# A change to a kernel

A Trainium2 kernel in raw Bass. Each change is traced through the code before it is run; then its result is given, and at the end why.

## The inputs

The reference program's inputs, by name, type and shape:

~~~text
dense_ctx: float32 [2048, 16]
ids: int32 [2048, 39]
tbl_0: float32 [1000, 32]
tbl_1: float32 [125000, 32]
tbl_2: float32 [12500, 32]
tbl_3: float32 [1250, 32]
tbl_4: float32 [1000, 32]
tbl_5: float32 [1250, 32]
tbl_6: float32 [125000, 32]
tbl_7: float32 [125000, 32]
tbl_8: float32 [1250, 32]
tbl_9: float32 [1250, 32]
tbl_10: float32 [1000, 32]
tbl_11: float32 [125000, 32]
tbl_12: float32 [1250, 32]
tbl_13: float32 [1000, 32]
tbl_14: float32 [125000, 32]
tbl_15: float32 [125000, 32]
tbl_16: float32 [1000, 32]
tbl_17: float32 [125000, 32]
tbl_18: float32 [1250, 32]
tbl_19: float32 [12500, 32]
tbl_20: float32 [1250, 32]
tbl_21: float32 [1250, 32]
tbl_22: float32 [1250, 32]
tbl_23: float32 [12500, 32]
tbl_24: float32 [12500, 32]
tbl_25: float32 [1250, 32]
tbl_26: float32 [1000, 32]
tbl_27: float32 [1250, 32]
tbl_28: float32 [1000, 32]
tbl_29: float32 [1000, 32]
tbl_30: float32 [12500, 32]
tbl_31: float32 [1250, 32]
tbl_32: float32 [12500, 32]
tbl_33: float32 [1250, 32]
tbl_34: float32 [1000, 32]
tbl_35: float32 [1000, 32]
tbl_36: float32 [1000, 32]
tbl_37: float32 [1250, 32]
tbl_38: float32 [1250, 32]
W_top1: float32 [208, 512]
b_top1: float32 [512]
W_top2: float32 [512, 256]
b_top2: float32 [256]
W_top3: float32 [256, 1]
L0_rec_W1: float32 [1521, 128]
L0_rec_W2: float32 [2496, 128]
~~~

## The kernel

This version passes the check below.

~~~python
from contextlib import ExitStack
import concourse.bass as bass
from concourse import mybir
F32 = mybir.dt.float32
BF16 = mybir.dt.bfloat16
I16 = mybir.dt.int16
I32 = mybir.dt.int32
ALU = mybir.AluOpType
ACT = mybir.ActivationFunctionType
P = 128
F = 39
D = 32
Q = 4
HID = 64
HALF_HID = HID // 2
FIN1 = 64
CONV2 = 128
B = 2048
TILES = B // P
CHUNKS = 2 * TILES
PAIRS = TILES // 2
PLACES = 32
HALF = PLACES // 2
SAMPLES = HALF * Q
SLICE = HALF * D
COLS = Q * SLICE
THIRDS = 3
ROWS = THIRDS * F
PRODUCTS = [(0, 4), (0, 1), (0, 2), (1, 2), (0, 3), (1, 3), (2, 3)]
STEPS = len(PRODUCTS)
LAST = STEPS - 1
W1T = -(-F * F // P)
W1LAST = F * F - (W1T - 1) * P
FH = -(-F // 2)
SLOT = 32
TOP = F - SLOT
F1A = -(-F // 4)
F1B = -(-TOP // 4)
F1 = F1A + F1B
GS = HID + F
GM = 2 * F
GROUPS = [3, 3, 2]
SPREAD = 2 * sum(GROUPS[:2])
DENSE = 16
PARTS = [slice(0, 19), slice(19, 32), slice(32, F)]
HOT = [26, 28, 29, 34, 35, 36]
N_HOT = len(HOT)
HOT_ROWS = 1000
HOT_P = 125
HOT_C = HOT_ROWS // HOT_P
HOT_TILES = TILES - 1
HOT_IDS = HOT_TILES * P
BANK_TILES = 5
HOT_BANKS = HOT_TILES // BANK_TILES
HOT_PLACE = [0, 1, 0, 1, 2, 1][:N_HOT]
HOT_DONE = [N_HOT - HOT_PLACE[::-1].index(u) for u in range(2)]
T1 = 512
T2 = 256
ROTATION = [(0, 0, 0), (1, 2, 5), (4, 10, 12), (15, 19, 18)]
LEFT, = set(range(1, F // 2 + 1)) - {min((ROTATION[v][g] - ROTATION[u][g]) % F, (ROTATION[u][g] - ROTATION[v][g]) % F)
                                     for u, v in PRODUCTS if v < 4 for g in range(THIRDS)}
ROTATION.append((0, LEFT))
COPIES = len(ROTATION)
AGAIN = max(r for rs in ROTATION for r in rs)
XROWS = F + AGAIN
BANKS = 2
PAIR = [(0, 2), (1, 3)]
RING = 4
AHEAD = 3
NEMB = 2
COPY_USES = [[t for t, uv in enumerate(PRODUCTS) if u in uv] for u in range(COPIES)]
LOAD_ORDER = sorted(range(COPIES), key=lambda u: COPY_USES[u][0])
def since(count, first):
    return count >= first
def build(nc, dense, ids, hot_ids, hot_rows, tables, W_top1, b_top1, W_top2, b_top2, W_top3, W1, W2,
          fold_c, to_columns_c, to_samples_c, xt, hot_t, y_out):
    with ExitStack() as ctx:
        def sb(name, shape, dt):
            return ctx.enter_context(nc.sbuf_tensor(name, shape, dt))
        def sem(name):
            return ctx.enter_context(nc.semaphore(name))
        ids_tile = [sb(f"ids_tile{u}", [P, F], I32) for u in range(2)]
        emb = [sb(f"emb{u}", [P, F * D], F32) for u in range(NEMB)]
        turned = sb("turned", [P, 2, PLACES, GS], F32)
        gst = [turned[:, u] for u in range(2)]
        copies = sb("copies", [P, 2 * COPIES - 1, COLS], F32)
        x_copy = [[copies[0:ROWS, 4 * s + u if u < 4 else 8, :] for s in range(2 if u < 4 else 1)] for u in range(COPIES)]
        blocks = sb("blocks", [P, 2 * RING, SLICE], F32)
        xdiag = sb("xdiag", [P, HALF, GM], F32)
        arena = sb("arena", [P, (FH + F1) * 2 * P], F32)
        gram2 = arena[:, 0:FH * 2 * P].rearrange("p (h b) -> p h b", h=FH)
        gram1 = arena[:, FH * 2 * P:].rearrange("p (h b) -> p h b", h=F1)
        w_fin2 = sb("w_fin2", [P, FH, CONV2], F32)
        w_fin1 = sb("w_fin1", [P, F1, FIN1], F32)
        w_swapped = sb("w_swapped", [P, F1B, FIN1], F32)
        w_pairs = sb("w_pairs", [P, STEPS, HID + HALF_HID], F32)
        hid_high = sb("hid_high", [P, 512], F32)
        to_columns = sb("to_columns", [P, P], F32)
        to_samples = sb("to_samples", [P, P], F32)
        fin_half = sb("fin_half", [FIN1, P], F32)
        z_conv2 = sb("z_conv2", [P, P], F32)
        z_rest = sb("z_rest", [FIN1 + DENSE, P], F32)
        dense_rows = sb("dense_rows", [P, TILES // 4, P], F32)
        wt1a = sb("wt1a", [CONV2, T1], F32)
        wt1b = sb("wt1b", [FIN1 + DENSE, T1], F32)
        wt2 = sb("wt2", [P, T1 // P, T2], F32)
        act1 = sb("act1", [P, T1 // P, P], F32)
        act2 = sb("act2", [P, T2 // P, P], F32)
        dense_in = hid_high[:, 0:TILES * DENSE].rearrange("p (t c) -> p t c", t=TILES)
        wt3 = sb("wt3", [P, T2 // P], F32)
        bias1 = sb("bias1", [P, T1 // P], F32)
        bias2 = sb("bias2", [P, T2 // P], F32)
        y_col = sb("y_col", [P, TILES], F32)
        y_row = sb("y_row", [TILES, P], F32)
        looked_up = sb("looked_up", [P, HOT_TILES, N_HOT, D], F32)
        row_number = sb("row_number", [P, HOT_C], F32)
        n_fold = W1T * STEPS * P // 2
        n_w1p = W1T * 3 * HID // 2
        fold = arena[:, 0:n_fold].bitcast(BF16).rearrange("p (t c) -> p t c", t=W1T)
        w1_parts = arena[:, n_fold:n_fold + n_w1p].bitcast(BF16).rearrange("p (s t k) -> p s t k", s=3, t=W1T)
        o = n_fold + n_w1p
        w1_in = arena[:, o:o + W1T * HID].rearrange("p (t k) -> p t k", t=W1T)
        w1_rem = arena[:, o + W1T * HID:o + 2 * W1T * HID].rearrange("p (t k) -> p t k", t=W1T)
        o_end = o + 2 * W1T * HID
        part = N_HOT * HOT_C * D
        words = turned[:, :, :, :].rearrange("p u r f -> p (u r f)")
        hot_table = words[0:HOT_P, 0:3 * part].rearrange("p (s n) -> p s n", s=3)
        upper = words[0:HOT_P, 0:3 * part].bitcast(BF16).rearrange("p (s n c d h) -> p s n c d h", s=3, n=N_HOT, c=HOT_C, h=2)
        upper = upper[:, :, :, :, :, 1]
        some = blocks[:, :, :].rearrange("p a b -> p (a b)").bitcast(I16)
        rest = words[:, 3 * part:].bitcast(I16)
        hot_index = [(some if n < 4 else rest)[0:HOT_P, n % 4 * HOT_IDS:(n % 4 + 1) * HOT_IDS] for n in range(N_HOT)]
        ones_places = [copies[0:HOT_P, 0:4, :].rearrange("p a b -> p (a b)"),
                       copies[0:HOT_P, 4:8, :].rearrange("p a b -> p (a b)"), arena[0:HOT_P, :]]
        hot_ones = [ones_places[n].bitcast(BF16)[:, 0:HOT_C * HOT_IDS].rearrange("p (c n) -> p c n", c=HOT_C)
                    for n in HOT_PLACE]
        hot_in = act2[0:N_HOT * TILES, 0, :].bitcast(I32)
        hot_narrow = act2[0:N_HOT * TILES, 1, :].bitcast(I16)[:, 0:P]
        hot_sum = act1[:, :, :].rearrange("p a b -> p (a b)")[:, 0:HOT_TILES * D].rearrange(
            "p (b t d) -> p b t d", b=HOT_BANKS, d=D)
        hidden = ctx.enter_context(nc.psum_tensor("hidden", [P, 2, BANKS, 512], F32))
        sums = ctx.enter_context(nc.psum_tensor("sums", [P, 4, 512], F32))
        gram = sums[:, 0:2, :]
        fin = sums[:, 2, :]
        misc = sums[:, 3, :]
        fin_conv2 = fin[:, 0:P]
        fin_final1 = fin[:, P:2 * P]
        outs2 = fin[:, 2 * P:4 * P].rearrange("p (m b) -> p m b", m=T2 // P)
        outs1 = misc[:, :].rearrange("p (m b) -> p m b", m=T1 // P)
        ids_loaded = [sem(f"ids_loaded{u}") for u in range(2)]
        gathered = [[sem(f"gathered{u}_{s}") for s in range(len(PARTS))] for u in range(NEMB)]
        consts_loaded = sem("consts_loaded")
        hot_in_loaded = sem("hot_in_loaded")
        hot_cast = sem("hot_cast")
        hot_stored = sem("hot_stored")
        hot_loaded = sem("hot_loaded")
        hot_index_loaded = [sem(f"hot_index_loaded{n}") for n in range(N_HOT)]
        hot_split = sem("hot_split")
        ones_ready = sem("ones_ready")
        hot_summed = sem("hot_summed")
        hot_copied = sem("hot_copied")
        hot_added = sem("hot_added")
        hot_ready = sem("hot_ready")
        placed = sem("placed")
        fold_loaded = sem("fold_loaded")
        w1_loaded = sem("w1_loaded")
        fin_loaded = sem("fin_loaded")
        fin_weights = sem("fin_weights")
        mlp_loaded = sem("mlp_loaded")
        zeroed = sem("zeroed")
        w1_split = sem("w1_split")
        w_folded = sem("w_folded")
        w_ready = sem("w_ready")
        cleared = sem("cleared")
        dense_turned = sem("dense_turned")
        dense_ready = sem("dense_ready")
        xt_ready = sem("xt_ready")
        spilled = [sem(f"spilled{u}") for u in range(2)]
        copied = [[sem(f"copied{u}_{s}") for s in range(len(x_copy[u]))] for u in range(COPIES)]
        multiplied = sem("multiplied")
        hid_pairs = sem("hid_pairs")
        hid_sorted = sem("hid_sorted")
        hid_turned = sem("hid_turned")
        xdiag_ready = sem("xdiag_ready")
        gram_filled = sem("gram_filled")
        gram_out = sem("gram_out")
        gram2_out = sem("gram2_out")
        fin_done = sem("fin_done")
        fin_half_out = sem("fin_half_out")
        fin_out = sem("fin_out")
        l1_done = sem("l1_done")
        l1_act = sem("l1_act")
        l2_done = sem("l2_done")
        l2_act = sem("l2_act")
        y_done = sem("y_done")
        y_copied = sem("y_copied")
        y_turned = sem("y_turned")
        y_ready = sem("y_ready")
        stored = sem("stored")
        def hot_banks(n):
            place = hidden[:, :, :, :].rearrange("p u b c -> p (u b) c") if n % 2 else sums
            return place[:, 0:HOT_BANKS, 0:BANK_TILES * 3 * D].rearrange("p b (t s d) -> p b t s d", s=3, d=D)
        ids_t = ids.rearrange("(t p) f -> t p f", p=P)
        block = ctx.enter_context(nc.Block())
        SPILLS = 2 * (len(PARTS) + 1)
        N_GROUPS = len(GROUPS)
        PAIRS_A_CHUNK = STEPS * BANKS
        def pairs_done(chunk, t, bank):
            return PAIRS_A_CHUNK * chunk + BANKS * t + bank + 1
        def gram_places(k, chunk, j):
            n = GROUPS[j] * Q
            col = k % 2 * HALF * Q + 2 * sum(GROUPS[:j]) * Q + k // 2 * P
            group = hidden[:, j] if chunk == CHUNKS - 1 and j < 2 else gram
            return slice(col, col + 2 * n), group[:, :, 0:n * F].rearrange("p u (b i) -> p i u b", i=F)
        def gathers(tile, s):
            part = PARTS[s]
            each = len([f for f in range(part.start, part.stop) if f not in HOT])
            return each * (tile // 2 + 1) + (part.stop - part.start - each if tile % 2 == 0 else 0)
        def loads_done(u, tile, k):
            return 16 * len(ROTATION[u]) * (tile + 1 if len(x_copy[u]) == 2 else 2 * tile + k + 1)
        @block.sync
        def _(sp):
            sp.dma_start(ids_tile[0][:, :], ids_t[0]).then_inc(ids_loaded[0], 16)
            sp.dma_start(hot_in, hot_ids.rearrange("n (t p) -> (n t) p", p=P)).then_inc(hot_in_loaded, 16)
            sp.wait_ge(zeroed, 1)
            sp.wait_ge(hot_cast, 1)
            sp.dma_start(hot_t.rearrange("n (t p) -> (n t) p", p=P), hot_narrow).then_inc(hot_stored, 16)
            sp.wait_ge(hot_stored, 16)
            for n in range(N_HOT):
                sp.dma_start(hot_index[n], hot_t[n, P:].partition_broadcast(HOT_P)).then_inc(hot_index_loaded[n], 16)
                if n == 0:
                    w1_hid = W1[0:(W1T - 1) * P, 0:HID].rearrange("(t p) k -> p t k", p=P)
                    sp.dma_start(w1_in[:, 0:W1T - 1, :], w1_hid).then_inc(w1_loaded, 16)
                    sp.dma_start(w1_in[0:W1LAST, W1T - 1, :], W1[(W1T - 1) * P:F * F, 0:HID]).then_inc(w1_loaded, 16)
            sp.dma_start(ids_tile[1][:, :], ids_t[1]).then_inc(ids_loaded[1], 16)
            sp.wait_ge(zeroed, 4)
            sp.dma_start(w_fin2[:, 0:FH - 1, :],
                         W2[0:(FH - 1) * P, :].rearrange("(h p) n -> p h n", p=P)).then_inc(fin_loaded, 16)
            sp.dma_start(w_fin2[0:HID, FH - 1, :], W2[(FH - 1) * P:F * HID, :]).then_inc(fin_loaded, 16)
            w1_fin = W1[:, HID:HID + FIN1].rearrange("(i j) k -> j i k", j=F)
            for c in range(4):
                rows = slice(c * SLOT, (c + 1) * SLOT)
                top = slice(c * SLOT, c * SLOT + TOP)
                n = len(range(c, F, 4))
                n_top = len(range(c, TOP, 4))
                sp.dma_start(w_fin1[rows, 0:n, :], w1_fin[0:SLOT, c::4, :]).then_inc(fin_loaded, 16)
                sp.dma_start(w_fin1[top, F1A:F1A + n_top, :],
                             w1_fin[SLOT:F, SLOT + c::4, :]).then_inc(fin_loaded, 16)
                sp.dma_start(w_swapped[rows, 0:n_top, :],
                             w1_fin[SLOT + c::4, 0:SLOT, :].rearrange("i j k -> j i k")).then_inc(fin_loaded, 16)
            with nc.allow_non_contiguous_dma(reason="a few hundred words"):
                sp.dma_start(wt3[:, :], W_top3.rearrange("(m p) n -> p (m n)", p=P)).then_inc(mlp_loaded, 16)
                sp.dma_start(bias1[:, :], b_top1.rearrange("(m p) -> p m", p=P)).then_inc(mlp_loaded, 16)
                sp.dma_start(bias2[:, :], b_top2.rearrange("(m p) -> p m", p=P)).then_inc(mlp_loaded, 16)
            sp.dma_start(wt1a[:, :], W_top1[FIN1:FIN1 + CONV2, :]).then_inc(mlp_loaded, 16)
            sp.dma_start(wt1b[0:FIN1, :], W_top1[0:FIN1, :]).then_inc(mlp_loaded, 16)
            sp.dma_start(wt1b[FIN1:FIN1 + DENSE, :],
                         W_top1[FIN1 + CONV2:FIN1 + CONV2 + DENSE, :]).then_inc(mlp_loaded, 16)
            sp.dma_start(wt2[:, :, :], W_top2.rearrange("(m p) n -> p m n", p=P)).then_inc(mlp_loaded, 16)
            def spill(p, u):
                tile = 2 * p + u
                if since(tile, 2):
                    for v in range(COPIES):
                        for k in range(2):
                            if k or len(x_copy[v]) == 2:
                                sp.wait_ge(copied[v][k % len(x_copy[v])], loads_done(v, tile - 2, k))
                for s, part in enumerate(PARTS):
                    sp.wait_ge(gathered[u][s], 16 * gathers(tile, s))
                    if tile and s == 1:
                        sp.wait_ge(placed, tile)
                    runs = [(part.start, part.stop, part.start)]
                    if s == 0:
                        runs.append((0, AGAIN, F))
                    for first, end, row in runs:
                        for h in range(2):
                            sp.dma_start(
                                xt[u, row:row + end - first, h, :].rearrange("f (s d) -> s f d", d=D),
                                emb[u][h::2, first * D:end * D].rearrange("s (f d) -> s f d", d=D),
                            ).then_inc(spilled[u], 16)
            def load_copies(p, u, k):
                chunk = 4 * p + 2 * u + k
                if k == 0:
                    sp.wait_ge(spilled[u], 16 * SPILLS * (p + 1))
                for v in LOAD_ORDER:
                    ahead = len(x_copy[v])
                    if since(chunk, ahead):
                        sp.wait_ge(multiplied, pairs_done(chunk - ahead, COPY_USES[v][-1], BANKS - 1))
                    elif v == 4:
                        sp.wait_ge(cleared, 3)
                    else:
                        sp.wait_ge(hot_summed, HOT_DONE[chunk])
                    for g, r in enumerate(ROTATION[v]):
                        sp.dma_start(x_copy[v][k % ahead][g::THIRDS, :],
                                     xt[u, r:r + F, k, :]).then_inc(copied[v][k % ahead], 16)
            def next_ids(p, u):
                sp.wait_ge(gathered[u][len(PARTS) - 1], 16 * gathers(2 * p + u, len(PARTS) - 1))
                sp.dma_start(ids_tile[u][:, :], ids_t[bass.ds(2 * p + 2 + u, 1)].rearrange("o p f -> (o p) f")
                             ).then_inc(ids_loaded[u], 16)
            def pair_body(p, last_pair):
                for u in range(2):
                    spill(p, u)
                    if not last_pair:
                        next_ids(p, u)
                    for k in range(2):
                        load_copies(p, u, k)
            pair_body(0, False)
            for p in range(1, PAIRS - 1):
                pair_body(p, False)
            pair_body(PAIRS - 1, True)
            sp.wait_ge(y_ready, 1)
            sp.dma_start(y_out.rearrange("(t p) c -> t (p c)", p=P), y_row[:, :]).then_inc(stored, 16)
            sp.wait_ge(stored, 16)
        @block.gpsimd
        def _(pool):
            def look_up(u, first=False):
                for f in range(F):
                    if f in HOT and not first:
                        continue
                    s = [part.start <= f < part.stop for part in PARTS].index(True)
                    pool.indirect_dma_start(
                        out=emb[u][:, f * D:(f + 1) * D], out_offset=None, in_=tables[f],
                        in_offset=bass.IndirectOffsetOnAxis(ap=ids_tile[u][:, f:f + 1], axis=0),
                    ).then_inc(gathered[u][s], 16)
            for u in range(2):
                pool.wait_ge(ids_loaded[u], 16)
                look_up(u, u == 0)
            for p in range(PAIRS - 1):
                for u in range(2):
                    pool.wait_ge(ids_loaded[u], 16 * (p + 2))
                    pool.wait_ge(xt_ready, 2 * p + u + 1)
                    pool.wait_ge(spilled[u], 16 * SPILLS * (p + 1))
                    look_up(u)
        @block.tensor
        def _(pe):
            def hidden_step(k, chunk, t):
                if t == 0 and since(chunk, 2):
                    pe.wait_ge(hid_turned, 2 * chunk - 2)
                for bank in range(BANKS):
                    pe.wait_ge(multiplied, pairs_done(chunk, t, bank))
                    for c in range(2):
                        at = 2 * ((PAIRS_A_CHUNK * k + BANKS * t + bank) % RING) + c
                        mm = nc.tensor.matmul(hidden[64 * c:64 * c + 64, k % 2, bank, :],
                                              w_pairs[0:ROWS, t, bank * HALF_HID:bank * HALF_HID + HID],
                                              blocks[0:ROWS, at, :], start=(t == 0), stop=(t == LAST))
                    mm.then_inc(hid_pairs, 1)
            def gram_group(k, chunk, j):
                if j == 0:
                    pe.wait_ge(hid_turned, 2 * chunk + 2)
                if j in (0, 2):
                    pe.wait_ge(xdiag_ready, 2 * chunk + 1 + j // 2)
                group = N_GROUPS * chunk + j
                into = gram
                if chunk == CHUNKS - 1 and j < 2:
                    into = hidden[:, j]
                elif chunk == CHUNKS - 1:
                    pe.wait_ge(gram_out, N_GROUPS * chunk)
                elif since(group, 1):
                    pe.wait_ge(gram_out, group)
                for r in range(2 * GROUPS[j]):
                    place = 2 * sum(GROUPS[:j]) + r
                    for half in range(2):
                        rows = slice(64 * half, 64 * half + 64)
                        mm = nc.tensor.matmul(into[0:GS, half, r * GM:(r + 1) * GM],
                                              gst[k // 2][rows, 2 * place + k % 2, 0:GS],
                                              xdiag[rows, place, :], start=True, stop=True)
                mm.then_inc(gram_filled, 1)
            def final_sums(tile, u, j):
                if j == 0:
                    pe.wait_ge(gram_out, 2 * N_GROUPS * (tile + 1))
                    if tile == TILES - 1:
                        pe.wait_ge(gram2_out, N_GROUPS)
                    if since(tile, 1):
                        pe.wait_ge(fin_out, 3 * tile)
                        pe.wait_ge(l2_act, tile)
                cols = slice(u * P, (u + 1) * P)
                n_all = FH + F1
                for n in range(n_all * j // 3, n_all * (j + 1) // 3):
                    if n < FH:
                        mm = nc.tensor.matmul(fin_conv2, w_fin2[:, n, :], gram2[:, n, cols],
                                              start=(n == 0), stop=(n == FH - 1))
                    else:
                        h = n - FH
                        c = h % 2
                        mm = nc.tensor.matmul(fin_final1[64 * c:64 * c + 64, :], w_fin1[:, h, :],
                                              gram1[:, h, cols], start=(h < 2), stop=(h >= F1 - 2))
                if j == 2:
                    mm.then_inc(fin_done, 1)
            def layer1(tile):
                pe.wait_ge(fin_out, 3 * (tile + 1))
                if since(tile, 1):
                    pe.wait_ge(y_copied, tile)
                for m in range(T1 // P):
                    nc.tensor.matmul(outs1[:, m, :], wt1a[:, m * P:(m + 1) * P], z_conv2[:, :], start=True, stop=False)
                    mm = nc.tensor.matmul(outs1[:, m, :], wt1b[:, m * P:(m + 1) * P], z_rest[:, :],
                                          start=False, stop=True)
                mm.then_inc(l1_done, 1)
            def layer2(tile):
                pe.wait_ge(l1_act, tile + 1)
                for m in range(T2 // P):
                    for c in range(T1 // P):
                        mm = nc.tensor.matmul(outs2[:, m, :], wt2[:, c, m * P:(m + 1) * P], act1[:, c, :],
                                              start=(c == 0), stop=(c == T1 // P - 1))
                mm.then_inc(l2_done, 1)
            def layer3(tile):
                pe.wait_ge(l2_act, tile + 1)
                for c in range(T2 // P):
                    mm = nc.tensor.matmul(misc[:, 0:1], act2[:, c, :], wt3[:, c:c + 1],
                                          start=(c == 0), stop=(c == T2 // P - 1))
                mm.then_inc(y_done, 1)
            def fold_weights():
                pe.wait_ge(w1_split, 5)
                pe.wait_ge(fold_loaded, 16)
                for m in range(STEPS):
                    for s in range(3):
                        for r in range(W1T):
                            mm = nc.tensor.matmul(misc[:, m * HID:(m + 1) * HID], fold[:, r, m * P:(m + 1) * P],
                                                  w1_parts[:, s, r, :], start=(s == 0 and r == 0),
                                                  stop=(s == 2 and r == W1T - 1))
                mm.then_inc(w_folded, 1)
            def look_up(n):
                if n == 1:
                    pe.wait_ge(dense_ready, 1)
                if n >= 2:
                    pe.wait_ge(hot_ready, n - 1)
                if n == 0:
                    pe.wait_ge(hot_split, 2)
                pe.wait_ge(ones_ready, HOT_C * (n + 1))
                banks = hot_banks(n)
                for t in range(HOT_TILES):
                    for c in range(HOT_C):
                        mm = nc.tensor.matmul(banks[:, t // BANK_TILES, t % BANK_TILES], hot_ones[n][:, c, t * P:(t + 1) * P],
                                              upper[:, :, n, c, :], start=(c == 0), stop=(c == HOT_C - 1))
                mm.then_inc(hot_summed, 1)
            pe.wait_ge(consts_loaded, 48)
            for t in range(TILES):
                mm = nc.tensor.matmul(hidden[0:DENSE, t // 8, t // 4 % 2, (t % 4) * P:(t % 4 + 1) * P],
                                      dense_in[:, t, :], to_columns[:, :], start=True, stop=True)
            mm.then_inc(dense_turned, 1)
            for n in range(N_HOT):
                if n == 3:
                    fold_weights()
                look_up(n)
            pe.wait_ge(hot_ready, N_HOT)
            pe.wait_ge(w_ready, 2)
            def pair_body(p, first):
                for k in range(4):
                    chunk = 4 * p + k
                    for t in range(STEPS):
                        hidden_step(k, chunk, t)
                        if t in (2, 4, 6):
                            j = t // 2 - 1
                            if k or not first:
                                gram_group((k - 1) % 4, chunk - 1, j)
                            if k == 1 and not first:
                                final_sums(2 * p - 1, 1, j)
                            if k == 3:
                                if first and j == 0:
                                    pe.wait_ge(fin_weights, 1)
                                final_sums(2 * p, 0, j)
                        if not first:
                            tile = 2 * p - 2 + k // 2
                            if k % 2 == 0 and t == 4:
                                layer1(tile)
                            if k % 2 == 0 and t == 6:
                                layer2(tile)
                            if k % 2 and t == 2:
                                layer3(tile)
            pair_body(0, True)
            pe.wait_ge(mlp_loaded, 16 * 7)
            for p in range(1, PAIRS):
                pair_body(p, False)
            gram_group(3, CHUNKS - 1, 0)
            gram_group(3, CHUNKS - 1, 1)
            layer1(TILES - 2)
            gram_group(3, CHUNKS - 1, 2)
            layer2(TILES - 2)
            layer3(TILES - 2)
            for j in range(3):
                final_sums(TILES - 1, 1, j)
            for layer in (layer1, layer2, layer3):
                layer(TILES - 1)
            pe.wait_ge(y_copied, TILES)
            nc.tensor.matmul(fin[0:TILES, 0:P], y_col[:, :], to_samples[:, :], start=True, stop=True).then_inc(y_turned, 1)
        @block.scalar
        def _(act):
            def sort_hidden(k, chunk):
                if since(chunk, 1):
                    act.wait_ge(hid_turned, 2 * chunk - 1)
                for bank in range(BANKS):
                    act.wait_ge(hid_pairs, pairs_done(chunk, LAST, bank))
                    for c in range(2):
                        q, other = 2 * c + bank, 2 * c + 1 - bank
                        op = nc.scalar.activation(hid_high[32 * q:32 * q + 32, :],
                                                  hidden[32 * other:32 * other + 32, k % 2, bank, :], ACT.Copy)
                op.then_inc(hid_sorted, 1)
                act.wait_ge(hid_sorted, 2 * chunk + 1)
                for q in (1, 3):
                    rows = slice(32 * q, 32 * q + 32)
                    op = nc.scalar.activation(hidden[rows, k % 2, 0, :], hidden[rows, k % 2, 1, :], ACT.Copy)
                op.then_inc(hid_sorted, 1)
            def place(tile):
                rows = emb[tile % 2][:, :].rearrange("p (f d) -> p f d", d=D)
                for n in range(N_HOT):
                    if n and HOT[n] == HOT[n - 1] + 1:
                        continue
                    end = next(m for m in range(n + 1, N_HOT + 1) if m == N_HOT or HOT[m] != HOT[n] + m - n)
                    op = nc.scalar.activation(rows[:, HOT[n]:HOT[n] + end - n, :], looked_up[:, tile - 1, n:end, :], ACT.Copy)
                op.then_inc(placed, 1)
            def spread_x(k, tile, chunk, part):
                places = slice(0, SPREAD) if part == 0 else slice(SPREAD, HALF)
                if part == 0 and k % 2 == 0:
                    act.wait_ge(xt_ready, tile + 1)
                    if tile + 2 < TILES:
                        act.wait_ge(spilled[tile % 2], 16 * SPILLS * (tile // 2 + 1))
                        place(tile + 2)
                if since(chunk, 1):
                    act.wait_ge(gram_filled, N_GROUPS * (chunk - 1) + 2 + part)
                for q in range(Q):
                    rows = slice(32 * q, 32 * q + 32)
                    op = nc.scalar.activation(
                        xdiag[rows, places, q % 2 * F:(q % 2 + 1) * F],
                        gst[k // 2][rows, 2 * places.start + k % 2:2 * places.stop:2, HID:GS], ACT.Copy)
                op.then_inc(xdiag_ready, 1)
            def gram_copy(k, tile, chunk, j):
                act.wait_ge(gram_filled, N_GROUPS * chunk + j + 1)
                if k % 2 == 0 and j == 0 and since(tile, 2):
                    act.wait_ge(fin_done, tile - 1)
                cols, g = gram_places(k, chunk, j)
                def copy(out, i, rows, last_copy=False):
                    op = nc.scalar.activation(out[:, :, cols].rearrange("p h (u b) -> p h u b", u=2), g[rows, i], ACT.Copy)
                    if last_copy:
                        op.then_inc(gram_out, 1)
                if chunk < CHUNKS - 1:
                    copy(gram2[0:HID, :], slice(0, F, 2), slice(0, HID))
                    copy(gram2[HID:P, 0:FH - 1], slice(1, F, 2), slice(0, HID))
                for c in range(4):
                    rows = slice(c * SLOT, (c + 1) * SLOT)
                    copy(gram1[rows, 0:len(range(c, F, 4))], slice(c, F, 4), slice(HID, HID + SLOT))
                    rows = slice(c * SLOT, c * SLOT + TOP)
                    copy(gram1[rows, F1A:F1A + len(range(c, TOP, 4))], slice(SLOT + c, F, 4),
                         slice(HID + SLOT, GS), last_copy=(c == 3))
            def fin_half_copy(tile):
                act.wait_ge(fin_done, tile + 1)
                nc.scalar.activation(fin_half[:, :], fin_final1[64:128, :], ACT.Copy).then_inc(fin_half_out, 1)
            def relu1(tile):
                act.wait_ge(l1_done, tile + 1)
                for m in range(T1 // P):
                    op = nc.scalar.activation(act1[:, m, :], outs1[:, m, :], ACT.Relu, bias=bias1[:, m:m + 1])
                op.then_inc(l1_act, 1)
            def relu2(tile):
                act.wait_ge(l2_done, tile + 1)
                for m in range(T2 // P):
                    op = nc.scalar.activation(act2[:, m, :], outs2[:, m, :], ACT.Relu, bias=bias2[:, m:m + 1])
                op.then_inc(l2_act, 1)
            def pair_body(p, first):
                for k in range(4):
                    chunk, tile, done = 4 * p + k, 2 * p + k // 2, 2 * p - 2 + k // 2
                    for t in range(STEPS):
                        if k % 2 == 0 and not first:
                            if t == 0:
                                fin_half_copy(done)
                            if t == 5:
                                relu1(done)
                        if t == LAST:
                            sort_hidden(k, chunk)
                            if chunk == CHUNKS - 1:
                                fin_half_copy(TILES - 2)
                        if t in (2, 4, 6) and (k or not first):
                            gram_copy((k - 1) % 4, 2 * p + (k - 1) // 2, chunk - 1, t // 2 - 1)
                        if t in (4, 6):
                            spread_x(k, tile, chunk, t // 2 - 2)
                        if k % 2 == 0 and not first and t == LAST:
                            relu2(done)
            act.dma_start(row_number[:, :], hot_rows).then_inc(hot_loaded, 16)
            for n, f in enumerate(HOT):
                act.dma_start(hot_table[:, 0, n * HOT_C * D:(n + 1) * HOT_C * D],
                              tables[f].rearrange("(p c) d -> p (c d)", c=HOT_C)).then_inc(hot_loaded, 16)
            act.dma_start(to_columns[:, :], to_columns_c).then_inc(consts_loaded, 16)
            act.dma_start(to_samples[:, :], to_samples_c).then_inc(consts_loaded, 16)
            act.dma_start(dense_in, dense.rearrange("(t p) c -> p t c", p=P)).then_inc(consts_loaded, 16)
            act.wait_ge(hot_index_loaded[1], 16)
            act.dma_start(fold, fold_c).then_inc(fold_loaded, 16)
            act.wait_ge(dense_turned, 1)
            for c in range(4):
                op = nc.scalar.activation(
                    dense_rows[32 * c:32 * c + DENSE, :, :].rearrange("p (a b) n -> p a b n", a=2),
                    hidden[0:DENSE, :, :, c * P:(c + 1) * P], ACT.Copy)
            op.then_inc(dense_ready, 1)
            for n in range(N_HOT):
                act.wait_ge(hot_summed, n + 1)
                if n:
                    act.wait_ge(hot_ready, n)
                nc.scalar.activation(hot_sum, hot_banks(n)[:, :, :, 2, :], ACT.Copy).then_inc(hot_copied, 1)
            act.wait_ge(hot_ready, N_HOT)
            place(1)
            act.wait_ge(cleared, 3)
            pair_body(0, True)
            act.wait_ge(mlp_loaded, 16 * 7)
            for p in range(1, PAIRS):
                pair_body(p, False)
            gram_copy(3, TILES - 1, CHUNKS - 1, 0)
            gram_copy(3, TILES - 1, CHUNKS - 1, 1)
            relu1(TILES - 2)
            gram_copy(3, TILES - 1, CHUNKS - 1, 2)
            relu2(TILES - 2)
            fin_half_copy(TILES - 1)
            relu1(TILES - 1)
            relu2(TILES - 1)
        @block.vector
        def _(dve):
            def turn_x(p, u):
                tile = 2 * p + u
                for s, part in enumerate(PARTS):
                    dve.wait_ge(gathered[u][s], 16 * gathers(tile, s))
                if tile:
                    dve.wait_ge(placed, tile)
                if since(tile, 2):
                    dve.wait_ge(gram_filled, 2 * N_GROUPS * (tile - 1))
                nc.vector.transpose(gst[u][:, :, HID:GS].rearrange("p r f -> p f r"),
                                    emb[u][:, :].rearrange("p (f d) -> p f d", d=D)).then_inc(xt_ready, 1)
            def two_slices(tile, bank):
                return tile[:, :].rearrange("p (c b n) -> p c b n", c=2, b=BANKS)[:, :, bank, :]
            def multiply(p, k, t):
                chunk = 4 * p + k
                u, v = PRODUCTS[t]
                for w in (u, v):
                    if COPY_USES[w][0] == t:
                        dve.wait_ge(copied[w][k % len(x_copy[w])], loads_done(w, 2 * p + k // 2, k % 2))
                for bank in range(BANKS):
                    n = PAIRS_A_CHUNK * k + BANKS * t + bank
                    if since(chunk, 1) or n >= RING:
                        dve.wait_ge(hid_pairs, pairs_done(chunk, t, bank) - RING)
                    at = 2 * (n % RING)
                    a, b = x_copy[u][k % len(x_copy[u])], x_copy[v][k % len(x_copy[v])]
                    if chunk >= CHUNKS - 2:
                        op = nc.vector.tensor_tensor(blocks[0:ROWS, at:at + 2, :], two_slices(a, bank),
                                                     two_slices(b, bank), ALU.mult)
                    else:
                        for c, q in enumerate(PAIR[bank]):
                            cols = slice(q * SLICE, (q + 1) * SLICE)
                            op = nc.vector.tensor_tensor(blocks[0:ROWS, at + c, :], a[:, cols], b[:, cols], ALU.mult)
                    op.then_inc(multiplied, 1)
            def copy_gram2(j):
                dve.wait_ge(gram_filled, N_GROUPS * (CHUNKS - 1) + j + 1)
                cols, g = gram_places(3, CHUNKS - 1, j)
                nc.vector.tensor_copy(gram2[0:HID, :, cols].rearrange("p h (u b) -> p h u b", u=2), g[0:HID, 0:F:2])
                nc.vector.tensor_copy(gram2[HID:P, 0:FH - 1, cols].rearrange("p h (u b) -> p h u b", u=2),
                                      g[0:HID, 1:F:2]).then_inc(gram2_out, 1)
            def turn_hidden(k, chunk):
                for high in (1, 0):
                    dve.wait_ge(hid_sorted, 2 * chunk + 2 - high)
                    if high and since(chunk, 4):
                        dve.wait_ge(gram_filled, N_GROUPS * (chunk - 3))
                    source = hid_high[:, :] if high else hidden[:, k % 2, 0, :]
                    nc.vector.transpose(gst[k // 2][:, k % 2::2, high * HALF_HID:high * HALF_HID + HALF_HID],
                                        source.rearrange("p (r d) -> p r d", d=D)).then_inc(hid_turned, 1)
            def final_copy(tile):
                dve.wait_ge(fin_half_out, tile + 1)
                nc.vector.tensor_tensor(z_rest[0:FIN1, :], fin_final1[0:FIN1, :], fin_half[:, :],
                                        ALU.add).then_inc(fin_out, 1)
                nc.vector.tensor_scalar(z_conv2[:, :], fin_conv2, 1.0, None, ALU.mult).then_inc(fin_out, 1)
                at = tile % 4 * 32
                nc.vector.tensor_scalar(z_rest[FIN1:FIN1 + DENSE, :], dense_rows[at:at + DENSE, tile // 4, :],
                                        1.0, None, ALU.mult).then_inc(fin_out, 1)
            def y_copy(tile):
                dve.wait_ge(y_done, tile + 1)
                nc.vector.tensor_scalar(y_col[:, bass.ds(tile, 1)], misc[:, 0:1], 1.0, None,
                                        ALU.mult).then_inc(y_copied, 1)
            nc.vector.memset(w1_in[96:P, W1T - 1, :], 0.0).then_inc(zeroed, 1)
            nc.vector.memset(w_fin2[:, FH - 1, :], 0.0).then_inc(zeroed, 1)
            nc.vector.memset(w_fin1[:, :, :], 0.0).then_inc(zeroed, 1)
            nc.vector.memset(w_swapped[:, :, :], 0.0).then_inc(zeroed, 1)
            dve.wait_ge(hot_in_loaded, 16)
            nc.vector.tensor_copy(hot_narrow, hot_in).then_inc(hot_cast, 1)
            nc.vector.memset(arena[:, o_end:], 0.0).then_inc(cleared, 1)
            dve.wait_ge(hot_loaded, 16 * (N_HOT + 1))
            flat = upper.rearrange("p s n c d -> p s (n c d)")
            nc.vector.tensor_tensor(hot_table[:, 1], hot_table[:, 0], flat[:, 0], ALU.subtract).then_inc(hot_split, 1)
            dve.wait_ge(hot_split, 1)
            nc.vector.tensor_tensor(hot_table[:, 2], hot_table[:, 1], flat[:, 1], ALU.subtract).then_inc(hot_split, 1)
            def indices_to_ones(n):
                dve.wait_ge(hot_index_loaded[n], 16)
                for c in range(HOT_C):
                    nc.vector.tensor_scalar(hot_ones[n][:, c, :], hot_index[n], row_number[0:HOT_P, c:c + 1], None,
                                            ALU.is_equal).then_inc(ones_ready, 1)
            def add_parts(n):
                dve.wait_ge(hot_copied, n + 1)
                banks = hot_banks(n)
                nc.vector.tensor_tensor(hot_sum, banks[:, :, :, 1, :], hot_sum, ALU.add).then_inc(hot_added, 1)
                dve.wait_ge(hot_added, n + 1)
                nc.vector.tensor_tensor(looked_up[:, :, n, :].rearrange("p (b t) d -> p b t d", b=HOT_BANKS),
                                        banks[:, :, :, 0, :], hot_sum, ALU.add).then_inc(hot_ready, 1)
            indices_to_ones(0)
            dve.wait_ge(w1_loaded, 32)
            nc.vector.tensor_copy(w1_parts[:, 0], w1_in).then_inc(w1_split, 1)
            dve.wait_ge(w1_split, 1)
            nc.vector.tensor_tensor(w1_rem, w1_in, w1_parts[:, 0], ALU.subtract).then_inc(w1_split, 1)
            dve.wait_ge(w1_split, 2)
            nc.vector.tensor_copy(w1_parts[:, 1], w1_rem).then_inc(w1_split, 1)
            dve.wait_ge(w1_split, 3)
            nc.vector.tensor_tensor(w1_in, w1_rem, w1_parts[:, 1], ALU.subtract).then_inc(w1_split, 1)
            dve.wait_ge(w1_split, 4)
            nc.vector.tensor_copy(w1_parts[:, 2], w1_in).then_inc(w1_split, 1)
            indices_to_ones(1)
            nc.vector.memset(xdiag[:, :, :], 0.0).then_inc(cleared, 1)
            nc.vector.memset(x_copy[4][0], 0.0).then_inc(cleared, 1)
            dve.wait_ge(hot_summed, 1)
            indices_to_ones(2)
            add_parts(0)
            dve.wait_ge(hot_summed, 2)
            indices_to_ones(3)
            add_parts(1)
            dve.wait_ge(w_folded, 1)
            folded = misc[:, 0:STEPS * HID].rearrange("p (m k) -> p m k", k=HID)
            nc.vector.tensor_copy(w_pairs[:, :, 0:HID], folded).then_inc(w_ready, 1)
            nc.vector.tensor_copy(w_pairs[:, :, HID:], folded[:, :, 0:HALF_HID]).then_inc(w_ready, 1)
            indices_to_ones(4)
            add_parts(2)
            dve.wait_ge(hot_summed, 4)
            indices_to_ones(5)
            for n in range(3, N_HOT):
                add_parts(n)
            dve.wait_ge(fin_loaded, 16 * 14)
            nc.vector.tensor_tensor(w_fin1[:, F1A - F1B:F1A, :], w_fin1[:, F1A - F1B:F1A, :], w_swapped[:, :, :],
                                    ALU.add).then_inc(fin_weights, 1)
            def pair_body(p, first, last_pair):
                for k in range(4):
                    done = 2 * p - 2 + k // 2
                    for t in range(STEPS):
                        if t == 0 and (k or not first):
                            turn_hidden((k - 1) % 4, 4 * p + k - 1)
                        of, step = (k, t + AHEAD) if t + AHEAD < STEPS else (k + 1, t + AHEAD - STEPS)
                        if not (last_pair and of == 4):
                            multiply(p, of, step)
                        if t == 3 and k % 2 == 0:
                            turn_x(p, k // 2)
                        if t == 1 and k % 2 == 0 and not first:
                            final_copy(done)
                        if t == 3 and k % 2 and not first:
                            y_copy(done)
            dve.wait_ge(ones_ready, HOT_C * N_HOT)
            for t in range(AHEAD):
                multiply(0, 0, t)
            pair_body(0, True, False)
            for p in range(1, PAIRS - 1):
                pair_body(p, False, False)
            pair_body(PAIRS - 1, False, True)
            turn_hidden(3, CHUNKS - 1)
            final_copy(TILES - 2)
            for j in range(N_GROUPS):
                copy_gram2(j)
            y_copy(TILES - 2)
            final_copy(TILES - 1)
            y_copy(TILES - 1)
            dve.wait_ge(y_turned, 1)
            nc.vector.tensor_copy(y_row[:, :], fin[0:TILES, 0:P]).then_inc(y_ready, 1)
def constants():
    import numpy as np
    fold = np.zeros((W1T * P, STEPS * P), "bfloat16")
    def pair(i, j, column):
        fold[i * F + j, column] = fold[j * F + i, column] = 1
    for t, (u, v) in enumerate(PRODUCTS):
        for g in range(min(len(ROTATION[u]), len(ROTATION[v]))):
            for i in range(F):
                pair((i + ROTATION[u][g]) % F, (i + ROTATION[v][g]) % F, t * P + THIRDS * i + g)
    fold = np.ascontiguousarray(fold.reshape(W1T, P, STEPS * P).transpose(1, 0, 2))
    order = [32 * (2 * h + q) + 2 * (2 * sum(GROUPS[:j]) + r) + k for k in range(2) for j in range(len(GROUPS))
             for h in range(2) for r in range(2 * GROUPS[j]) for q in range(2)]
    to_columns = np.eye(P, dtype="float32")[:, order]
    numbers = np.full((P, HOT_C), -1, "float32")
    numbers[0:HOT_P] = np.arange(HOT_ROWS).reshape(HOT_P, HOT_C)
    return fold, to_columns, np.ascontiguousarray(to_columns.T), numbers
def kernel(**inputs):
    import numpy as np
    import concourse.bacc as bacc
    from concourse.bass_utils import run_bass_kernel_spmd
    nc = bacc.Bacc("TRN2", target_bir_lowering=False, num_devices=1)
    fold, to_columns, to_samples, numbers = constants()
    arrays = {n: np.ascontiguousarray(inputs[n]) for n in
              ["dense_ctx", "ids", *[f"tbl_{f}" for f in range(F)], "W_top1", "b_top1", "W_top2", "b_top2",
               "W_top3", "L0_rec_W1", "L0_rec_W2"]}
    arrays |= {"fold": fold, "to_columns": to_columns, "to_samples": to_samples, "hot_rows": numbers,
               "hot_ids": np.ascontiguousarray(inputs["ids"][:, HOT].T)}
    arrays = {f"in_{n}": a for n, a in arrays.items()}
    d = {n: nc.dram_tensor(n, a.shape, mybir.dt.from_np(a.dtype), kind="ExternalInput").ap()
         for n, a in arrays.items()}
    y = nc.dram_tensor("out_y", (B, 1), F32, kind="ExternalOutput").ap()
    xt = nc.dram_tensor("xt", (2, XROWS, 2, SAMPLES * D), F32, kind="Internal").ap()
    hot_t = nc.dram_tensor("hot_t", (N_HOT, B), I16, kind="Internal").ap()
    build(nc, d["in_dense_ctx"], d["in_ids"], d["in_hot_ids"], d["in_hot_rows"], [d[f"in_tbl_{f}"] for f in range(F)], d["in_W_top1"], d["in_b_top1"],
          d["in_W_top2"], d["in_b_top2"], d["in_W_top3"], d["in_L0_rec_W1"], d["in_L0_rec_W2"],
          d["in_fold"], d["in_to_columns"], d["in_to_samples"], xt, hot_t, y)
    r = run_bass_kernel_spmd(nc, [arrays], core_ids=[0])
    return r.results[0]["out_y"]
~~~

## The check

Each version is built for the chip and then run in the instruction-level simulator with its race detector on. The run must end, and the outputs must be finite and agree with the reference within bounds. A version can fail by a data race, a semaphore race, a deadlock, NaN or inf, wrong values, a read of memory that it has not written, or a refusal by the build. The simulator fills memory that was never written with NaN and refuses most reads of bytes that still belong to an earlier tile.

## Change 1, to the kernel above

~~~diff
--- before.py
+++ after.py
@@ -50,6 +50,7 @@
 HOT_C = HOT_ROWS // HOT_P
 HOT_TILES = TILES - 1
 HOT_IDS = HOT_TILES * P
+N_FIRST = 3
 BANK_TILES = 5
 HOT_BANKS = HOT_TILES // BANK_TILES
 HOT_PLACE = [0, 1, 0, 1, 2, 1][:N_HOT]
@@ -70,6 +71,8 @@
 NEMB = 2
 COPY_USES = [[t for t, uv in enumerate(PRODUCTS) if u in uv] for u in range(COPIES)]
 LOAD_ORDER = sorted(range(COPIES), key=lambda u: COPY_USES[u][0])
+def hot_ids_of(n):
+    return B if n < N_FIRST else HOT_IDS
 def since(count, first):
     return count >= first
 def build(nc, dense, ids, hot_ids, hot_rows, tables, W_top1, b_top1, W_top2, b_top2, W_top3, W1, W2,
@@ -129,11 +132,12 @@
         upper = upper[:, :, :, :, :, 1]
         some = blocks[:, :, :].rearrange("p a b -> p (a b)").bitcast(I16)
         rest = words[:, 3 * part:].bitcast(I16)
-        hot_index = [(some if n < 4 else rest)[0:HOT_P, n % 4 * HOT_IDS:(n % 4 + 1) * HOT_IDS] for n in range(N_HOT)]
+        hot_index = [(some[0:HOT_P, n * B:n * B + hot_ids_of(n)] if n < 4 else
+                      rest[0:HOT_P, (n - 4) * HOT_IDS:(n - 3) * HOT_IDS]) for n in range(N_HOT)]
         ones_places = [copies[0:HOT_P, 0:4, :].rearrange("p a b -> p (a b)"),
                        copies[0:HOT_P, 4:8, :].rearrange("p a b -> p (a b)"), arena[0:HOT_P, :]]
-        hot_ones = [ones_places[n].bitcast(BF16)[:, 0:HOT_C * HOT_IDS].rearrange("p (c n) -> p c n", c=HOT_C)
-                    for n in HOT_PLACE]
+        hot_ones = [ones_places[place].bitcast(BF16)[:, 0:HOT_C * hot_ids_of(n)].rearrange("p (c n) -> p c n", c=HOT_C)
+                    for n, place in enumerate(HOT_PLACE)]
         hot_in = act2[0:N_HOT * TILES, 0, :].bitcast(I32)
         hot_narrow = act2[0:N_HOT * TILES, 1, :].bitcast(I16)[:, 0:P]
         hot_sum = act1[:, :, :].rearrange("p a b -> p (a b)")[:, 0:HOT_TILES * D].rearrange(
@@ -162,6 +166,8 @@
         hot_added = sem("hot_added")
         hot_ready = sem("hot_ready")
         placed = sem("placed")
+        first_summed = sem("first_summed")
+        first_placed = sem("first_placed")
         fold_loaded = sem("fold_loaded")
         w1_loaded = sem("w1_loaded")
         fin_loaded = sem("fin_loaded")
@@ -200,6 +206,9 @@
         def hot_banks(n):
             place = hidden[:, :, :, :].rearrange("p u b c -> p (u b) c") if n % 2 else sums
             return place[:, 0:HOT_BANKS, 0:BANK_TILES * 3 * D].rearrange("p b (t s d) -> p b t s d", s=3, d=D)
+        def first_rows(n):
+            place = hidden[:, 1, 0, :] if n % 2 else sums[:, HOT_BANKS - 1, :]
+            return place[:, BANK_TILES * 3 * D:BANK_TILES * 3 * D + D]
         ids_t = ids.rearrange("(t p) f -> t p f", p=P)
         block = ctx.enter_context(nc.Block())
         SPILLS = 2 * (len(PARTS) + 1)
@@ -215,7 +224,8 @@
         def gathers(tile, s):
             part = PARTS[s]
             each = len([f for f in range(part.start, part.stop) if f not in HOT])
-            return each * (tile // 2 + 1) + (part.stop - part.start - each if tile % 2 == 0 else 0)
+            first = len([f for f in range(part.start, part.stop) if f not in HOT[:N_FIRST]])
+            return each * (tile // 2 + 1) + (first - each if tile % 2 == 0 else 0)
         def loads_done(u, tile, k):
             return 16 * len(ROTATION[u]) * (tile + 1 if len(x_copy[u]) == 2 else 2 * tile + k + 1)
         @block.sync
@@ -227,7 +237,7 @@
             sp.dma_start(hot_t.rearrange("n (t p) -> (n t) p", p=P), hot_narrow).then_inc(hot_stored, 16)
             sp.wait_ge(hot_stored, 16)
             for n in range(N_HOT):
-                sp.dma_start(hot_index[n], hot_t[n, P:].partition_broadcast(HOT_P)).then_inc(hot_index_loaded[n], 16)
+                sp.dma_start(hot_index[n], hot_t[n, B - hot_ids_of(n):].partition_broadcast(HOT_P)).then_inc(hot_index_loaded[n], 16)
                 if n == 0:
                     w1_hid = W1[0:(W1T - 1) * P, 0:HID].rearrange("(t p) k -> p t k", p=P)
                     sp.dma_start(w1_in[:, 0:W1T - 1, :], w1_hid).then_inc(w1_loaded, 16)
@@ -266,8 +276,11 @@
                                 sp.wait_ge(copied[v][k % len(x_copy[v])], loads_done(v, tile - 2, k))
                 for s, part in enumerate(PARTS):
                     sp.wait_ge(gathered[u][s], 16 * gathers(tile, s))
-                    if tile and s == 1:
-                        sp.wait_ge(placed, tile)
+                    if s == 1:
+                        if tile:
+                            sp.wait_ge(placed, tile)
+                        else:
+                            sp.wait_ge(first_placed, N_FIRST)
                     runs = [(part.start, part.stop, part.start)]
                     if s == 0:
                         runs.append((0, AGAIN, F))
@@ -314,7 +327,7 @@
         def _(pool):
             def look_up(u, first=False):
                 for f in range(F):
-                    if f in HOT and not first:
+                    if f in (HOT[:N_FIRST] if first else HOT):
                         continue
                     s = [part.start <= f < part.stop for part in PARTS].index(True)
                     pool.indirect_dma_start(
@@ -422,13 +435,22 @@
                     pe.wait_ge(dense_ready, 1)
                 if n >= 2:
                     pe.wait_ge(hot_ready, n - 1)
+                    pe.wait_ge(first_placed, min(n - 1, N_FIRST))
                 if n == 0:
                     pe.wait_ge(hot_split, 2)
                 pe.wait_ge(ones_ready, HOT_C * (n + 1))
                 banks = hot_banks(n)
+                skip = hot_ids_of(n) - HOT_IDS
+                for c in range(HOT_C if skip else 0):
+                    for s in range(3):
+                        mm = nc.tensor.matmul(first_rows(n), hot_ones[n][:, c, 0:P], upper[:, s, n, c, :],
+                                              start=(c == 0 and s == 0), stop=(c == HOT_C - 1 and s == 2))
+                if skip:
+                    mm.then_inc(first_summed, 1)
                 for t in range(HOT_TILES):
                     for c in range(HOT_C):
-                        mm = nc.tensor.matmul(banks[:, t // BANK_TILES, t % BANK_TILES], hot_ones[n][:, c, t * P:(t + 1) * P],
+                        mm = nc.tensor.matmul(banks[:, t // BANK_TILES, t % BANK_TILES],
+                                              hot_ones[n][:, c, skip + t * P:skip + (t + 1) * P],
                                               upper[:, :, n, c, :], start=(c == 0), stop=(c == HOT_C - 1))
                 mm.then_inc(hot_summed, 1)
             pe.wait_ge(consts_loaded, 48)
@@ -441,6 +463,7 @@
                     fold_weights()
                 look_up(n)
             pe.wait_ge(hot_ready, N_HOT)
+            pe.wait_ge(first_placed, N_FIRST)
             pe.wait_ge(w_ready, 2)
             def pair_body(p, first):
                 for k in range(4):
@@ -587,6 +610,9 @@
                     hidden[0:DENSE, :, :, c * P:(c + 1) * P], ACT.Copy)
             op.then_inc(dense_ready, 1)
             for n in range(N_HOT):
+                if n < N_FIRST:
+                    act.wait_ge(first_summed, n + 1)
+                    nc.scalar.activation(emb[0][:, HOT[n] * D:(HOT[n] + 1) * D], first_rows(n), ACT.Copy).then_inc(first_placed, 1)
                 act.wait_ge(hot_summed, n + 1)
                 if n:
                     act.wait_ge(hot_ready, n)
@@ -614,6 +640,8 @@
                     dve.wait_ge(gathered[u][s], 16 * gathers(tile, s))
                 if tile:
                     dve.wait_ge(placed, tile)
+                else:
+                    dve.wait_ge(first_placed, N_FIRST)
                 if since(tile, 2):
                     dve.wait_ge(gram_filled, 2 * N_GROUPS * (tile - 1))
                 nc.vector.transpose(gst[u][:, :, HID:GS].rearrange("p r f -> p f r"),
~~~

### Trace

1. The hunks in order.
- `N_FIRST = 3`, and `hot_ids_of(n)` gives 2048 for n < 3, else 1920.
- `hot_index`: n < 4 now starts at `n * B` in `some` (the I16 view of `blocks`); n = 4, 5 stay in `rest`.
- `hot_ones[n]` takes `HOT_C * hot_ids_of(n)` bf16 columns of its place.
- New semaphores `first_summed` and `first_placed`.
- `first_rows(n)`: columns 480:512 of `hidden[:, 1, 0, :]` for odd n, of `sums[:, 2, :]` for even n.
- `gathers` recounts the first gather of `emb[0]`.
- SP loads `hot_t[n, B - hot_ids_of(n):]`; `spill` of tile 0 waits for `first_placed` at 3.
- Pool skips `HOT[:3]` on the first gather.
- PE: a new wait on `first_placed`, 24 matmuls into `first_rows(n)`, `first_summed` incremented, the main matmuls shifted by `skip`, and a final wait for `first_placed` at 3.
- ACT copies `first_rows(n)` into `emb[0]` and increments `first_placed`.
- DVE `turn_x` of tile 0 waits for `first_placed` at 3.

2. Do the index views fit? `blocks` is 8 × 512 fp32 words, which is 8192 int16. The four ranges are 0:2048, 2048:4096, 4096:6144 and 6144:8064, disjoint and inside. `rest` keeps 0:1920 and 1920:3840. The source slice is `hot_t[n, 0:]` (2048 ids) for n < 3 and `hot_t[n, 128:]` for the others, so both sides match. `hot_t` is written whole by the DMA from `hot_narrow`, awaited through `hot_stored`.

3. Do the one-hot views fit? `copies[0:HOT_P, 0:4, :]` is 4 × 2048 fp32 words, 16384 bf16. `HOT_PLACE` is [0, 1, 0, 1, 2, 1], so n = 0, 1, 2 use places 0, 1, 0 and need 8 × 2048 = 16384 columns, an exact fit. Slot 8 of `copies` (`x_copy[4]`) is not touched. `indices_to_ones` writes 2048 columns from 2048 indices. `indices_to_ones(2)` reuses place 0 after `dve.wait_ge(hot_summed, 1)`, which sits on the last matmul of `look_up(0)`. The Trainium skill, "TensorE: Matmul & The Clock Gate", states that matmuls start and end in program order, so the new matmuls have also read their ones by then.

4. Do the gather counts agree? `PARTS` are 0:19, 19:32, 32:39. Part 1 holds hot fields 26, 28, 29, so `each` = 10 and `first` = 10; tile 0 expects 10, and Pool issues 13 − 3 = 10. Part 2 holds 34, 35, 36, so `each` = 4 and `first` = 7; tile 0 expects 7, and Pool issues 7. Tile 2 expects 8 + 3 = 11, which is 7 + 4. Tile 1 expects 10 and 4 on `gathered[1]`. The counts are consistent.

5. Are the accumulation groups sound? `HOT_BANKS` = 3 and each bank uses columns 0:480. `first_rows(0)` and `first_rows(2)` lie in `sums` bank 2; `hidden[:, 1, 0, :]` is index 2 of the `(u b)` view. So `first_rows(n)` shares a bank with `hot_banks(n)[:, 2]`, the bank of t = 10..14. The group of 24 matmuls (lhsT 125 × 128 bf16, rhs 125 × 32 bf16) starts with `start=True` at c = 0, s = 0 and is closed before the loop over t begins. A later `start=True` in that bank clears written-bits but not data, so columns 480:512 keep the sum of the three parts. With `skip` = 128, tile t reads columns 128 + 128t, the ids of tile t + 1, as before. The values are right.

6. Can the new waits be met? `first_summed` reaches n + 1 inside `look_up(n)` for n = 0, 1, 2. PE waits for `first_placed` at 1, 2, 3, 3 for n = 2, 3, 4, 5. ACT's copy n needs `first_summed` at n + 1 and its own loop trip n − 1, which needs `hot_summed` at n and `hot_ready` at n − 1. For n = 2: PE needs `first_placed` 1, given by copy 0, which needs only `look_up(0)` and the dense copies. For n = 4: copy 2 needs `hot_summed` 2 and `hot_ready` 1, both earlier. No cycle forms, and SP's and DVE's waits for 3 come after all of this.

7. Is the write to `emb[0]` ordered? ACT writes columns 832:864, 896:928 and 928:960; Pool no longer gathers those fields. The spill of part 1 and `turn_x` both wait for `first_placed` at 3; part 0 spills fields 0:19 only. `place(2)` overwrites them after `xt_ready` and `spilled`. SBUF is covered.

8. Is `first_rows(n)` free when PE writes it? For n = 0 it is the first use of `sums`. For n = 1 the dense product sits in `hidden[0:DENSE, 1, 0]`, and `pe.wait_ge(dense_ready, 1)` comes first. For n = 2, `first_placed` 1 and `hot_ready` 1 order it after copy 0 and both readers of `hot_banks(0)`.

9. Is ACT's read of `first_rows(n)` ordered against the main matmuls of the same `look_up`? ACT runs `act.wait_ge(first_summed, n + 1)` and then reads bank 2, all 128 partitions. PE, after `mm.then_inc(first_summed, 1)`, enters `for t in range(HOT_TILES)` with no wait in between. For n = 0, t = 0..9 write banks 0 and 1; t = 10 writes `sums` bank 2, columns 0:96, and t = 14 columns 384:480, on all 128 partitions. The only PE wait on `first_placed` stands under `if n >= 2`, at the top of the function, with the value `min(n - 1, N_FIRST)`, which covers copy n − 2 and never copy n. The wait `act.wait_ge(hot_summed, n + 1)` stands after the new copy, so it does not hold the copy back either. The 40 matmuls of t = 10..14 and the ACT copy therefore have no edge in either direction. The bytes are disjoint, but the Trainium skill, "PSUM — Partial Sum Buffer", states that two engines on one bank and quadrant collide whether or not they touch the same columns, and that the guard has to go by bank. For n = 0 ACT may also arrive late, since it first waits for `hot_index_loaded[1]` and `dense_turned` and runs four copies. This is an unordered PSUM bank access, repeated for n = 1 in `hidden` and for n = 2.

10. Is the new copy ordered against DVE's reads of that bank? `add_parts(n)` waits for `hot_copied` n + 1, incremented by the ACT instruction that follows the new copy on a FIFO queue, so the DVE reads start behind it. Copy 1 reads `hidden` while `add_parts(0)` reads `sums`, and copy 2 the other way round, so those never share a bank. `fold_weights` writes `sums` bank 3, apart from bank 2.

11. Weighing: shapes, counts, values and liveness hold by steps 2 to 8 and 10. The one fault is step 9: ACT's read of `first_rows(0)` in `sums` bank 2 has no semaphore edge to the matmuls of t = 10..14 in the same bank, and the edge is missing on every schedule. It is first met in `look_up(0)`. A pass would need the detector to track PSUM by address alone. The forecast is a data race by PSUM bank conflict.

Verdict before the run: it fails with a data race (chance of passing: 10 in 100).

### Result

The version failed with a data race.

~~~text
PsumBankConflict: PSUM bank conflict (core 0): PE WRITE(sums) and the earlier Activation READ(sums) both use PSUM bank 6, partitions 0-31, and nothing orders them: the earlier instruction is Activation instruction #16 and engine PE is only synchronized with Activation instructions through #0.
Prior Instruction I-7306 : ACT Activation wait:S[first_summed]>=1 out=[dt.float32@emb0_set+832:[[1248, 128], [1, 32]]] in=[dt.float32@sums_set+1504:[[2048, 128], [1, 32]], 0, 1, 0] func=ActivationFunctionType.Copy  update:S[first_placed]++1
Current Instruction I-2826 :  PE Matmult out=[dt.float32@sums_set+1024:[[2048, 128], [1, 96]]] in=[dt.bfloat16@turned_set+1:[[13184, 125], [3072, 3], [2, 32]], dt.bfloat16@copies_set+1408:[[36864, 125], [1, 128]]] start_tensor_calc=True stop_tensor_calc=False tile_size=(128, 128) tile_position=(0, 0) 
~~~

## Trying a fix

Step 9 found it: Activation #16, the copy of `first_rows(0)` (`sums` +1504), and the t = 10 matmul (`sums` +1024, 96 columns) share PSUM bank 6 unordered. PE must wait for copy n before t = 10; the same line serves n = 1 and 2.

~~~diff
--- before.py
+++ after.py
@@ -449,4 +449,6 @@
                     mm.then_inc(first_summed, 1)
                 for t in range(HOT_TILES):
+                    if skip and t == (HOT_BANKS - 1) * BANK_TILES:
+                        pe.wait_ge(first_placed, n + 1)
                     for c in range(HOT_C):
                         mm = nc.tensor.matmul(banks[:, t // BANK_TILES, t % BANK_TILES],
~~~

Before t = 10 PE now waits for `first_placed` at n + 1, so copy n has left the shared bank. The new risk is a deadlock, but copy n needs only `first_summed` at n + 1, the dense copies and ACT's trip n - 1, with `hot_summed` at n and `hot_ready` at n - 1. None needs the held matmuls. Later writes to the bank already stand behind `hot_ready`. A hidden fault elsewhere remains possible, but a pass is likely. Chance of passing: 90 in 100.

The patched version passed the check.

The run confirms that the wait before t = 10 removes the conflict and lets the run end; it was not run on a chip. This cures the fault for n = 0, 1, 2 and gives up the overlap of copy n with t = 10..14; t = 0..9 may still overlap it. The forecast's "copy n needs only" is false: ACT first passes `act.wait_ge(hot_index_loaded[1], 16)`, which needs none of the held matmuls.

## Why change 1 failed

The deciding rule comes from the Trainium skill, "PSUM — Partial Sum Buffer": two engines may not touch one bank and quadrant unordered, even at disjoint columns.

The kernel at the top has the same main matmuls apart from their one-hot column offsets, but there ACT read their results only behind `hot_summed`.

A chip would be harmed when the accesses overlap in time: the skill reports a collision error and mostly wrong data for the reader (not run).

The trace in hindsight. The trace's verdict was right, and step 9 decided it. The result settles the doubt in step 11: the detector does not track PSUM by address alone, since it reported two accesses at disjoint columns by their bank and partitions.

Two phrases of the trace are too broad. Step 9 calls the wait under `if n >= 2` the only PE wait on `first_placed`, but `pe.wait_ge(first_placed, N_FIRST)` also stands after the loop over `look_up`, as step 1 lists; it comes after the matmuls at fault and orders none of them. Step 6 says that copy 0 needs only `look_up(0)` and the dense copies, but ACT also passes `act.wait_ge(hot_index_loaded[1], 16)` first, as step 9 notes. Neither changes the verdict.

Step 10's order rests on the ACT queue in change 1. In the patched version a semaphore chain gives the same order: copy n raises `first_placed`, PE waits for it before t = 10, and only then can `hot_summed`, `hot_copied` and the DVE reads of `add_parts(n)` follow.

To carry over. When a change puts a new matmul output in spare columns of a PSUM bank and signals its reader early, list the later matmuls into that bank and the quadrants read, and check that each is ordered against the read; disjoint columns do not separate two engines within a bank and quadrant.
